# A change to a kernel

A Trainium2 kernel in Tile for eight cores. Each change is traced through the code before it is run; then its result is given, and at the end why.

## The inputs

From the reference program:

~~~python
kernel_name = 'mk_conv_preact_d1_conv_nchw512_a931c7'
_drawn_inputs = setup_float32
def setup_float32(seed: int = 0):
    np.random.seed(seed)
    _w = jnp.asarray
    def _rec_inputs():
        import jax
        import jax.numpy as jnp
        _gk = jax.random.key(0)
        x = -7.109e-05 + 0.9999 * jax.random.normal(jax.random.fold_in(_gk, 1), (8, 512, 128, 128), jnp.float32)
        return x
    x = _rec_inputs()
    def _L0_conv_setup():
        import jax, jax.numpy as jnp
        import numpy as np
        GROUPS = 32
        C = 512
        CG = C // GROUPS
        B, H, W = (8, 128, 128)
        EPS = 1e-05
        def _gn(x, w, b):
            m = jnp.mean(x, axis=(2, 3), keepdims=True)
            v = jnp.mean((x - m) ** 2, axis=(2, 3), keepdims=True)
            xn = (x - m) * jax.lax.rsqrt(v + EPS)
            return xn * w[None, :, None, None] + b[None, :, None, None]
        def _conv1x1(x, w, b):
            return jnp.einsum('nchw,oc->nohw', x, w) + b[None, :, None, None]
        key = jax.random.key(0)
        ks = jax.random.split(key, 12)
        s = lambda k, shape: jax.random.normal(k, shape, dtype=jnp.float32) * 0.05
        return {'x': jax.random.normal(ks[0], (B, C, H, W), dtype=jnp.float32), 'w_cc': s(ks[1], (CG, 2 * CG)), 'b_cc': s(ks[2], (CG,)), 'gn1_w': jnp.ones((CG,), jnp.float32), 'gn1_b': jnp.zeros((CG,), jnp.float32), 'w_s1': s(ks[3], (CG, CG)), 'b_s1': s(ks[4], (CG,)), 'w_ph': s(ks[5], (CG, CG)), 'b_ph': s(ks[6], (CG,)), 'w_pw': s(ks[7], (CG, CG)), 'b_pw': s(ks[8], (CG,)), 'w_s3': s(ks[9], (CG, CG, 3, 3)), 'b_s3': s(ks[10], (CG,)), 'gn2_w': jnp.ones((CG,), jnp.float32), 'gn2_b': jnp.zeros((CG,), jnp.float32)}
    _L0_conv_all = _L0_conv_setup()
    _L0_conv_in = {k: v for k, v in _L0_conv_all.items() if k in ('w_cc', 'b_cc', 'gn1_w', 'gn1_b', 'w_s1', 'b_s1', 'w_ph', 'b_ph', 'w_pw', 'b_pw', 'w_s3', 'b_s3', 'gn2_w', 'gn2_b', )}
    del _L0_conv_all
    return {
        "x": x,
        "L0_conv_w_cc": _L0_conv_in["w_cc"],
        "L0_conv_b_cc": _L0_conv_in["b_cc"],
        "L0_conv_gn1_w": _L0_conv_in["gn1_w"],
        "L0_conv_gn1_b": _L0_conv_in["gn1_b"],
        "L0_conv_w_s1": _L0_conv_in["w_s1"],
        "L0_conv_b_s1": _L0_conv_in["b_s1"],
        "L0_conv_w_ph": _L0_conv_in["w_ph"],
        "L0_conv_b_ph": _L0_conv_in["b_ph"],
        "L0_conv_w_pw": _L0_conv_in["w_pw"],
        "L0_conv_b_pw": _L0_conv_in["b_pw"],
        "L0_conv_w_s3": _L0_conv_in["w_s3"],
        "L0_conv_b_s3": _L0_conv_in["b_s3"],
        "L0_conv_gn2_w": _L0_conv_in["gn2_w"],
        "L0_conv_gn2_b": _L0_conv_in["gn2_b"],
    }
def setup_float32(seed=0):
    import zlib
    import numpy as np
    out = dict(_drawn_inputs(seed))
    spreads = {'L0_conv_gn1_w': (1.0, 0.2),
     'L0_conv_gn1_b': (0.0, 0.8),
     'L0_conv_gn2_w': (1.0, 0.6),
     'L0_conv_gn2_b': (0.0, 0.8)}
    factors = {'L0_conv_w_s1': 22.983,
     'L0_conv_b_s1': 8.0,
     'L0_conv_w_ph': 8.0,
     'L0_conv_b_ph': 8.0,
     'L0_conv_w_pw': 8.0,
     'L0_conv_b_pw': 8.0,
     'L0_conv_b_s3': 64.0}
    for name, (base, spread) in spreads.items():
        noise = np.random.default_rng([zlib.crc32(name.encode()), seed]).standard_normal(out[name].shape)
        drawn = base * np.exp(spread * noise) if base else spread * noise
        out[name] = jnp.asarray(drawn.astype(out[name].dtype))
    for name, factor in factors.items():
        out[name] = (out[name] * factor).astype(out[name].dtype)
    return out
def setup_inputs():
    return {k: jnp.asarray(v).astype(jnp.bfloat16) for k, v in setup_float32(0).items()}
~~~

## The kernel

This version passes the check below.

~~~python
import numpy as np
from concourse import mybir
import concourse.bass as bass
from concourse.replica_groups import get_dma_mask_from_physical, logical_to_physical_core_id
BF = mybir.dt.bfloat16
F32 = mybir.dt.float32
ALU = mybir.AluOpType
ACTF = mybir.ActivationFunctionType
AX = mybir.AxisListType
STEPS = 36
ROOT = 4
SPLIT = 2
SLOTS = 4
GROUPS = 256
NPIX = 16384
EPS = 1e-5
assert 7 * STEPS + ROOT == GROUPS
def input_shard_spec():
    return {}
def _low_bit(mask):
    return mask & -mask
def _tables():
    p = np.arange(128)
    rb, c = p // 16, p % 16
    same = (rb[:, None] == np.arange(8)[None, :]).astype(np.float32)
    dn = (rb[:, None] + 1 == np.arange(8)[None, :]).astype(np.float32)
    up = (rb[:, None] - 1 == np.arange(8)[None, :]).astype(np.float32)
    mask = np.concatenate([same, dn, up], 1)
    avg_all = np.full((128, 128), 1.0 / (128 * 2048), np.float32)
    avg_ch = (c[:, None] == c[None, :]).astype(np.float32) / 8.0
    rep = np.zeros((128, 128), np.float32)
    rep[:16] = (np.arange(16)[:, None] == c[None, :])
    return np.concatenate([mask, avg_all, avg_ch, rep], 1).astype(np.float32)
def kernel(tc, ins, outs):
    nc = tc.nc
    x, out = ins["x"], outs[0]
    xv = x[:, :, :, :].rearrange("b (g c) (s r q) w -> (b g) r c s (q w)", c=16, r=8, q=2)
    ov = out[:, :, :, :].rearrange("b (g c) (s r q) w -> (b g) r c s (q w)", c=16, r=8, q=2)
    pid_sp = nc.sync.partition_id()
    pid_act = nc.scalar.partition_id()
    order_dep = mybir.DependencyInfo(mybir.DependencyClass.NoSync, mybir.DependencyReason.DATA)
    sync_dep = mybir.DependencyInfo(mybir.DependencyClass.Sync, mybir.DependencyReason.DATA)
    tab = nc.inline_tensor(_tables(), "tab")
    from contextlib import ExitStack
    with ExitStack() as es:
        const = es.enter_context(tc.tile_pool(name="const", bufs=1))
        work = es.enter_context(tc.tile_pool(name="work", bufs=2))
        small = es.enter_context(tc.tile_pool(name="small", bufs=4))
        ypool = es.enter_context(tc.tile_pool(name="yp", bufs=3, space=bass.MemoryType.PSUM))
        ppool = es.enter_context(tc.tile_pool(name="pp", bufs=1, space=bass.MemoryType.PSUM))
        qpool = es.enter_context(tc.tile_pool(name="pq", bufs=1, space=bass.MemoryType.PSUM))
        NX = 7
        stores = []
        xts = [const.tile([128, 16, 128], BF, name=f"xt{i}") for i in range(NX)]
        def load(k):
            xt = xts[k % NX]
            src = xv[bass.ds((pid_act * STEPS + (ROOT - 1 - k + GROUPS)) % GROUPS, 1)]
            d = nc.scalar.dma_start(out=xt[:].rearrange("p (s q) w -> p s (q w)", q=2), in_=src.rearrange("g r c s f -> (g r) c s f"),
                                **({"cond": (pid_act != 0)} if k >= ROOT else {}))
            if stores:
                tc.add_manual_dep(d.ins, stores[-1].ins.name, order_dep, reason="a semaphore of the loads holds no store back")
        def flat(t):
            return t[:].rearrange("p h w -> p (h w)")
        def mat(ap):
            return ap.rearrange("p r o -> p (r o)")
        warmup = const.tile([128, 512], BF, name="warmup")
        nc.vector.memset(warmup[:], 0.0)
        for t in xts[ROOT:]:
            nc.vector.memset(t[:], 0.0)
        def param(n):
            return ins["L0_conv_" + n]
        wT = const.tile([16, 2, 16], BF, name="wT")
        w1 = const.tile([16, 16], BF, name="w1")
        nc.sync.dma_start(out=w1[:], in_=param("w_s1")[:, :])
        nc.sync.dma_start(out=wT[:, 0], in_=param("w_ph")[:, :].rearrange("o j -> j o"))
        nc.sync.dma_start(out=wT[:, 1], in_=param("w_pw")[:, :].rearrange("o j -> j o"))
        b1 = const.tile([16, 1], BF, name="b1")
        nc.gpsimd.dma_start(out=b1[:], in_=param("b_s1")[:].rearrange("(c o) -> c o", o=1))
        vb = const.tile([128, 5], BF, name="vb")
        for i, n in enumerate(["b_ph", "b_pw", "gn1_b", "gn2_w", "gn2_b"]):
            nc.gpsimd.dma_start(out=vb[:, i:i + 1], in_=param(n)[:].rearrange("(r c o) -> r c o", r=1, o=1).to_broadcast([8, 16, 1]))
        w3c = const.tile([16, 16, 9], BF, name="w3c")
        nc.sync.dma_start(out=w3c[:], in_=param("w_s3")[:, :, :, :].rearrange("o c a b -> c o (a b)"))
        T = const.tile([128, 24 + 3 * 128], F32, name="T")
        nc.sync.dma_start(out=T[:], in_=tab[:, :])
        mask, avg_all, avg_ch = T[:, 0:24], T[:, 24:152], T[:, 152:280]
        w3b = const.tile([128, 16, 9], BF, name="w3b")
        rep = const.tile([16, 128], BF, name="rep")
        mhalf = const.tile([128, 1], F32, name="mhalf")
        nc.vector.memset(mhalf[:], -0.5)
        epst = const.tile([128, 2], F32, name="epst")
        nc.vector.memset(epst[:, 0:1], 0.0)
        nc.vector.memset(epst[:, 1:2], EPS)
        warm = const.tile([128, 1], F32, name="warm")
        w1r = const.tile([16, 8, 16], BF, name="w1r")
        wTr = const.tile([16, 2, 8, 16], BF, name="wTr")
        comp = const.tile([128, 34], F32, name="comp")
        vec = const.tile([128, 5], F32, name="vec")
        whc = const.tile([128, 32], F32, name="whc")
        wh = const.tile([128, 8, 16], BF, name="wh")
        ww = const.tile([128, 8, 16], BF, name="ww")
        pb = const.tile([128, 2], F32, name="pb")
        cw = const.tile([128, 1], F32, name="cw")
        gn2w, gn2b = vec[:, 3:4], vec[:, 4:5]
        def gate_weights_mm():
            nc.vector.tensor_copy(w1r[:], w1[:].rearrange("k (r c) -> k r c", r=1).to_broadcast([16, 8, 16]))
            nc.vector.tensor_copy(wTr[:], wT[:].rearrange("k s (r o) -> k s r o", r=1).to_broadcast([16, 2, 8, 16]))
            pc = qpool.tile([128, 512], F32, name="pq")
            nc.tensor.matmul(pc[:, 0:32], mat(w1r[:]), wT[:].rearrange("k s o -> k (s o)"), start=True, stop=True)
            for s in range(2):
                nc.tensor.matmul(pc[:, 32 + s:33 + s], mat(wTr[:, s]), b1[:], start=True, stop=True)
            nc.vector.tensor_copy(rep[:], T[0:16, 280:408])
            nc.tensor.matmul(pc[:, 64:208], rep[:], w3c[:].rearrange("c o t -> c (o t)"), start=True, stop=True)
            return pc
        def gate_weights(pc):
            nc.vector.tensor_copy(comp[:], pc[:, 0:34])
            nc.vector.tensor_scalar(whc[:], comp[:, 0:32], 1.0 / 128, None, ALU.mult)
            nc.vector.tensor_copy(ww[:], whc[:, 16:32].rearrange("p (r o) -> p r o", r=1).to_broadcast([128, 8, 16]))
            same3 = mask[:, 0:8].rearrange("p (r o) -> p r o", o=1).to_broadcast([128, 8, 16])
            nc.vector.tensor_tensor(wh[:], whc[:, 0:16].rearrange("p (r o) -> p r o", r=1).to_broadcast([128, 8, 16]), same3, ALU.mult)
        def biases():
            nc.vector.tensor_copy(vec[:], vb[:])
            nc.vector.tensor_tensor(pb[:], comp[:, 32:34], vec[:, 0:2], ALU.add)
        def channel_weight():
            nc.scalar.activation(cw[:], vec[:, 2:3], ACTF.Sigmoid)
        wown = const.tile([128, 3, 8, 16], BF, name="wown")
        wadj = [const.tile([128, 3, 8, 16], BF, name=f"wadj{q}") for q in range(2)]
        wcor = [const.tile([128, 3, 2, 16], BF, name=f"wcor{q}") for q in range(2)]
        t1 = [const.tile([128, 3, 8, 16], BF, name=f"t1{q}") for q in range(2)]
        t2 = [const.tile([128, 3, 8, 16], BF, name=f"t2{q}") for q in range(2)]
        def taps(a, n):
            return w3b[:, :, 3 * a:3 * a + 3].rearrange("p (r o) b -> p b r o", r=1).to_broadcast([128, 3, n, 16])
        def band(i):
            return mask[:, 8 * i:8 * i + 8].rearrange("p (b r o) -> p b r o", b=1, o=1).to_broadcast([128, 3, 8, 16])
        def conv_weights(pc):
            nc.vector.tensor_copy(w3b[:].rearrange("p o t -> p (o t)"), pc[:, 64:208])
            nc.vector.tensor_tensor(wown[:], taps(1, 8), band(0), ALU.mult)
        def conv_weights_adjacent(eng, q):
            eng.tensor_tensor(t1[q][:], taps(2 - 2 * q, 8), band(0), ALU.mult)
            eng.tensor_tensor(t2[q][:], taps(2 * q, 8), band(1 + q), ALU.mult)
            eng.tensor_tensor(wadj[q][:], t1[q][:], t2[q][:], ALU.add)
            eng.memset(wcor[q][:], 0.0)
            eng.tensor_tensor(wcor[q][:, :, q:q + 1, :], taps(2 * q, 1),
                              mask[:, 7 - 7 * q:8 - 7 * q].rearrange("p (b r o) -> p b r o", b=1, r=1).to_broadcast([128, 3, 1, 16]), ALU.mult)
        def warm_pe(n):
            y = ypool.tile([128, 2, 4, 128], F32, name="y")
            for _ in range(n):
                nc.tensor.matmul(y[:, 0], warmup[:, 0:128], warmup[:], start=True, stop=True)
        NSX = 2
        sxs = [const.tile([128, 16, 132], BF, name=f"sx{i}") for i in range(NSX)]
        for t in sxs:
            nc.vector.memset(t[:, :, 0:2], 0.0)
            nc.vector.memset(t[:, :, 130:132], 0.0)
        slots = [[const.tile([128, 2048], BF, name=f"slot{i}_{r}") for r in range(7)] for i in range(SLOTS)]
        all_slots = [t[:] for s in slots for t in s]
        cc = es.enter_context(tc.collective(replica_groups=[list(range(8))], shared_outs=all_slots, sems=SLOTS * 8 + 1 + 7 * SPLIT))
        recv = [cc.sems[7 * i:7 * i + 7] for i in range(SLOTS)]
        cred = cc.sems[7 * SLOTS:8 * SLOTS]
        sig = cc.sems[8 * SLOTS]
        early = [cc.sems[8 * SLOTS + 1 + 7 * i:8 * SLOTS + 8 + 7 * i] for i in range(SPLIT)]
        def half(ap, h):
            return ap.rearrange("p (a b q) w -> p b a q w", b=2, q=2)[:, h]
        def fhalf(ap, h):
            return ap.rearrange("p (a b f) -> p b a f", a=4, b=2)[:, h]
        def block(ap, h):
            return ap[:, 1024 * h:1024 * h + 1024]
        def plane(ap, h, q):
            return ap.rearrange("p (a b q) w -> p b q a w", b=2, q=2)[:, h, q]
        def store(i, tile_ap, h=None):
            if h is None:
                dst, src = ov[i], tile_ap.rearrange("p (s f) -> p s f", s=8)
            else:
                dst, src = ov[i].rearrange("r c (a b) f -> r b c a f", b=2)[:, h], block(tile_ap, h).rearrange("p (a f) -> p a f", a=4)
            d = nc.sync.dma_start(out=dst, in_=src, cond=(pid_sp == 0))
            if len(stores) >= 4:
                tc.add_manual_dep(d.ins, stores[-4].ins.name, sync_dep, reason="keep the queues short for the signals")
            stores.append(d)
        class Group:
            def __init__(self, k):
                self.x = xts[k % NX]
        live = [Group(k) for k in range(STEPS)]
        def halve(k):
            g = live[k]
            g.h1 = work.tile([128, 16, 64], F32, name="h1", bufs=1)
            (nc.gpsimd if k else nc.vector).tensor_tensor(g.h1[:], g.x[:, :, 0:64], g.x[:, :, 64:128], ALU.add)
        def square(k):
            g = live[k]
            g.st = small.tile([128, 2], F32, name="st")
            junk = work.tile([128, 2048], BF, name="junk", bufs=1)
            nc.scalar.activation(junk[:], flat(g.x), ACTF.Square, accum_out=g.st[:, 1:2])
        def rowsum(k):
            g = live[k]
            g.rows = small.tile([128, 16], F32, name="rows")
            nc.vector.tensor_reduce(g.rows[:], g.h1[:], AX.X, ALU.add)
            nc.vector.tensor_reduce(g.st[:, 0:1], g.rows[:], AX.X, ALU.add)
        def stats_mm(k, pp):
            g = live[k]
            g.pp = pp
            nc.tensor.matmul(pp[:, 144:146], avg_all, g.st[:], start=True, stop=True)
        def stats_var(k):
            g = live[k]
            g.me = small.tile([128, 2], F32, name="me")
            nc.vector.tensor_tensor(g.me[:], g.pp[:, 144:146], epst[:], ALU.add)
            var = small.tile([128, 1], F32, name="var")
            nc.vector.scalar_tensor_tensor(var[:], g.me[:, 0:1], g.me[:, 0:1], g.me[:, 1:2], ALU.mult, ALU.subtract, reverse1=True)
            g.rs = small.tile([128, 1], F32, name="rs")
            nc.gpsimd.tensor_tensor(g.rs[:], var[:], mhalf[:], ALU.pow)
            g.m128 = small.tile([128, 1], F32, name="m128")
            nc.vector.tensor_scalar(g.m128[:], g.me[:, 0:1], 128.0, None, ALU.mult)
        def normalise(k):
            g = live[k]
            g.xn = work.tile([128, 16, 128], BF, name="xn")
            nc.vector.tensor_scalar(flat(g.xn), flat(g.x), g.me[:, 0:1], g.rs[:], ALU.subtract, ALU.mult)
        def normalise_rows(k):
            g = live[k]
            g.rowsn = small.tile([128, 16], BF, name="rowsn")
            nc.vector.tensor_scalar(g.rowsn[:], g.rows[:], g.m128[:], g.rs[:], ALU.subtract, ALU.mult)
        def gate_mm(k, pp):
            g = live[k]
            g.pg = pp
            for j in range(16):
                nc.tensor.matmul(pp[:, 0:128], mat(ww[:]), g.xn[:, j, :], start=(j == 0), stop=(j == 15))
            nc.tensor.matmul(pp[:, 128:144], mat(wh[:]), g.rowsn[:], start=True, stop=True)
        def gates(k):
            g = live[k]
            g.pw = small.tile([128, 128], BF, name="pw")
            nc.scalar.activation(g.pw[:], g.pg[:, 0:128], ACTF.Sigmoid, bias=pb[:, 1:2])
            g.ph = small.tile([128, 16, 2], BF, name="ph")
            nc.scalar.activation(g.ph[:], g.pg[:, 128:144].rearrange("p (h t) -> p h t", t=1).to_broadcast([128, 16, 2]),
                                 ACTF.Sigmoid, bias=pb[:, 0:1])
        def gate_w(k, h=None):
            g = live[k]
            if not h:
                g.sx1 = work.tile([128, 16, 128], BF, name="sx1", bufs=1)
            if h is None:
                nc.vector.tensor_tensor(g.sx1[:], g.xn[:], g.pw[:].rearrange("p (r w) -> p r w", r=1).to_broadcast([128, 16, 128]), ALU.mult)
            else:
                nc.vector.tensor_tensor(half(g.sx1[:], h), half(g.xn[:], h),
                                        g.pw[:].rearrange("p (a q w) -> p a q w", a=1, q=1).to_broadcast([128, 4, 2, 128]), ALU.mult)
        def gate_h(k, h=None):
            g = live[k]
            g.sx = sxs[k % NSX]
            for q in [slice(0, 16)] if h is None else [slice(2 * h + q, 16, 4) for q in range(2)]:
                n = 16 if h is None else 4
                nc.vector.tensor_tensor(g.sx[:, q, 2:130].rearrange("p h (w t) -> p h w t", t=2),
                                        g.sx1[:, q, :].rearrange("p h (w t) -> p h w t", t=2),
                                        g.ph[:, q, :].rearrange("p h (w t) -> p h w t", w=1).to_broadcast([128, n, 64, 2]), ALU.mult)
        def weigh(k):
            g = live[k]
            g.xc = work.tile([128, 16, 128], BF, name="xc")
            nc.scalar.activation(flat(g.xc), flat(g.xn), ACTF.Identity, scale=cw[:])
        def mains(k, h):
            g = live[k]
            if h == 0:
                g.y = []
                g.bst = small.tile([128, 4, 6], F32, name="bst")
            y = ypool.tile([128, 2, 4, 128], F32, name="y")
            g.y.append(y)
            for i in range(2):
                for q in range(2):
                    src, W = (plane(g.sx[:], h, 1 - q), wadj[q]) if i else (plane(g.sx[:], h, q), wown)
                    for b in range(3):
                        nc.tensor.matmul(y[:, q], mat(W[:, b]), src[:, :, 1 + b:129 + b], start=(i == 0 and b == 0), stop=(i == 1 and b == 2))
                        yield
        def corners(k, h):
            g = live[k]
            y = g.y[h]
            for b in range(3):
                for q in range(2):
                    src = plane(g.sx[:], 1 - h, 1 - q)
                    n = 4 if q != h else 3
                    o, i = (4 - n, 0) if q == 0 else (0, 4 - n)
                    K = slice(96, 128) if q == 0 else slice(0, 32)
                    M = slice(0, 32) if q == 0 else slice(96, 128)
                    nc.tensor.matmul(y[M, q, o:o + n, :], wcor[q][K, b].rearrange("p r o -> p (r o)"),
                                     src[K, i:i + n, 1 + b:129 + b], start=False, stop=True, skip_group_check=True)
        def conv_stats(k, h):
            g = live[k]
            for q in range(2):
                nc.vector.bn_stats(g.bst[:, 2 * h + q, :], g.y[h][:, q].rearrange("p s w -> p (s w)"))
        def conv_aggr(k):
            g = live[k]
            g.mv = small.tile([128, 2], F32, name="mv")
            nc.vector.bn_aggr(g.mv[:], g.bst[:].rearrange("p a b -> p (a b)"))
            nc.vector.scalar_tensor_tensor(g.mv[:, 1:2], g.mv[:, 0:1], g.mv[:, 0:1], g.mv[:, 1:2], ALU.mult, ALU.add)
        def conv_mm(k):
            g = live[k]
            g.pq = qpool.tile([128, 512], F32, name="pq")
            nc.tensor.matmul(g.pq[:, 0:2], avg_ch, g.mv[:], start=True, stop=True)
        def conv_scale(k):
            g = live[k]
            me2 = small.tile([128, 2], F32, name="me2")
            nc.vector.tensor_tensor(me2[:], g.pq[:, 0:2], epst[:], ALU.add)
            var2 = small.tile([128, 1], F32, name="var2")
            nc.vector.scalar_tensor_tensor(var2[:], me2[:, 0:1], me2[:, 0:1], me2[:, 1:2], ALU.mult, ALU.subtract, reverse1=True)
            rs2 = small.tile([128, 1], F32, name="rs2")
            nc.gpsimd.tensor_tensor(rs2[:], var2[:], mhalf[:], ALU.pow)
            g.me2, g.rs2 = me2, rs2
        def conv_shift(k):
            g = live[k]
            g.a2 = small.tile([128, 1], F32, name="a2")
            nc.vector.tensor_scalar(g.a2[:], g.rs2[:], gn2w, None, ALU.mult)
            g.b2 = small.tile([128, 1], F32, name="b2")
            nc.vector.scalar_tensor_tensor(g.b2[:], g.me2[:, 0:1], g.a2[:], gn2b, ALU.mult, ALU.subtract, reverse1=True)
        def spatial(k, h):
            g = live[k]
            if h == 0:
                g.s = work.tile([128, 16, 128], BF, name="s")
                g.res = work.tile([128, 2048], BF, name="res")
            nc.scalar.activation(half(g.s[:], h).rearrange("p a q w -> p q a w"), g.y[h][:], ACTF.Sigmoid, bias=g.b2[:], scale=g.a2[:])
        def product(k, h):
            g = live[k]
            nc.vector.tensor_tensor(fhalf(flat(g.s), h), fhalf(flat(g.s), h), fhalf(flat(g.xc), h), ALU.mult)
        def residual(k, h):
            g = live[k]
            out = fhalf(g.res[:], h) if k >= SPLIT else block(g.res[:], h).rearrange("p (a f) -> p a f", a=4)
            (nc.gpsimd if k >= SPLIT else nc.vector).tensor_tensor(out, fhalf(flat(g.s), h), fhalf(flat(g.x), h), ALU.add)
        def send(k, h=None):
            res = live[k].res
            sk = slots[k % SLOTS]
            sems = early[k] if h == 0 else recv[k % SLOTS]
            def part(t):
                return t[:] if h is None else block(t[:], h)
            for arm in tc.SwitchCoreId([mybir.EngineType.Pool], n=128):
                rank = arm.logical % 8
                root = arm.logical - rank
                rp = logical_to_physical_core_id(root)
                if rank:
                    if k >= SLOTS:
                        cc.wait_inc(cred[k % SLOTS], 1, block_collective=True)
                    cc.remote_dma(part(sk[rank - 1]), part(res), remote_sem=sems[rank - 1], pid=rp % 8,
                                  routing_id=arm.pa.rid, dma_engine_mask=get_dma_mask_from_physical(int(arm), rp))
                else:
                    peers = [logical_to_physical_core_id(root + r) for r in range(1, 8)]
                    if k == 0 and not h:
                        cc.wait_entry_barrier(synchronizes=all_slots)
                    if k > SLOTS:
                        cc.wait_inc(sig, 7, block_collective=True)
                    if k >= SLOTS:
                        for i, p in enumerate(peers):
                            cc.remote_sem_update(cred[k % SLOTS], pid=p % 8, routing_id=arm.pa.rid,
                                                 dma_engine_mask=_low_bit(get_dma_mask_from_physical(rp, p)),
                                                 release=[sk[i][:]], local_sem=sig)
                    if k == STEPS - 1:
                        cc.wait_inc(sig, 7, block_collective=True)
                    for i, p in enumerate(peers):
                        cc.wait_inc(sems[i], get_dma_mask_from_physical(p, rp).bit_count(), acquire=[part(sk[i])])
            if k < ROOT:
                store(ROOT - 1 - k, res[:], h)
            for r in range(7):
                store((r + 1) * STEPS + ROOT - 1 - k, sk[r][:], h)
        def step(k):
            def on(f, j, *args):
                if 0 <= j < STEPS:
                    f(j, *args)
            on(conv_stats, k - 1, 1)
            on(normalise_rows, k + 1)
            on(conv_aggr, k - 1)
            on(normalise, k + 1)
            on(weigh, k)
            on(square, k + 2)
            if k + NX - 3 < STEPS:
                load(k + NX - 3)
            m0 = mains(k, 0) if k < STEPS else iter(())
            for _ in range(8):
                next(m0, None)
            on(conv_mm, k - 1)
            for _ in m0:
                pass
            on(conv_scale, k - 1)
            on(rowsum, k + 2)
            on(conv_shift, k - 1)
            on(corners, k, 0)
            on(conv_stats, k, 0)
            pp = ppool.tile([128, 512], F32, name="pp") if k + 1 < STEPS else None
            on(gate_mm, k + 1, pp)
            on(stats_mm, k + 2, pp)
            on(spatial, k - 1, 0)
            on(gates, k + 1)
            on(spatial, k - 1, 1)
            on(halve, k + 3)
            on(product, k - 1, 0)
            if k <= SPLIT:
                on(residual, k - 1, 0)
                on(send, k - 1, 0)
                on(product, k - 1, 1)
                on(residual, k - 1, 1)
                on(send, k - 1, 1)
            on(stats_var, k + 2)
            on(gate_w, k + 1)
            if k > SPLIT:
                on(residual, k - 1, 0)
                on(product, k - 1, 1)
            on(gate_h, k + 1)
            if k < STEPS:
                for _ in mains(k, 1):
                    pass
            on(corners, k, 1)
            if k > SPLIT:
                on(residual, k - 1, 1)
                on(send, k - 1)
        def fill():
            load(0)
            load(1)
            nc.scalar.activation(warm[:], mhalf[:], ACTF.Sigmoid)
            warm_pe(12)
            halve(0)
            square(0)
            halve(1)
            load(2)
            square(1)
            pc = gate_weights_mm()
            warm_pe(4)
            rowsum(0)
            pp = ppool.tile([128, 512], F32, name="pp")
            stats_mm(0, pp)
            warm_pe(6)
            gate_weights(pc)
            stats_var(0)
            conv_weights(pc)
            conv_weights_adjacent(nc.gpsimd, 0)
            conv_weights_adjacent(nc.gpsimd, 1)
            normalise(0)
            normalise_rows(0)
            biases()
            pp = ppool.tile([128, 512], F32, name="pp")
            gate_mm(0, pp)
            load(3)
            gates(0)
            channel_weight()
            rowsum(1)
            stats_mm(1, pp)
            warm_pe(5)
            load(4)
            square(2)
            gate_w(0, 0)
            gate_h(0, 0)
            gate_w(0, 1)
            gate_h(0, 1)
            for _ in mains(0, 0):
                pass
            corners(0, 0)
            stats_var(1)
            normalise(1)
            normalise_rows(1)
            weigh(0)
            halve(2)
            m1 = mains(0, 1)
            for _ in range(6):
                next(m1)
            pp = ppool.tile([128, 512], F32, name="pp")
            gate_mm(1, pp)
            for _ in m1:
                pass
            conv_stats(0, 0)
            gates(1)
            rowsum(2)
            stats_mm(2, pp)
            corners(0, 1)
            gate_w(1)
            gate_h(1)
            stats_var(2)
            halve(3)
        E = mybir.EngineType
        with tc.manual_schedule(engines={E.PE, E.DVE, E.Activation, E.Pool}):
            fill()
            for k in range(1, STEPS + 1):
                step(k)
~~~

## The check

Each version is built for the chip and then run in the instruction-level simulator with its race detector on. The run must end, and the outputs must be finite and agree with the reference within bounds. A version can fail by a data race, a semaphore race, a deadlock, NaN or inf, wrong values, a read of memory that it has not written, or a refusal by the build. The simulator fills memory that was never written with NaN and refuses most reads of bytes that still belong to an earlier tile. Tile gives a tile its slot at its first write; tiles of one tag take their slots in the order in which the code first writes them, while other ready work may be reordered; a deadlock over slots is found when the kernel is built. The race detector takes semaphore waits and drains, with what follows from them, as order. Queue order serves between TensorE's matmuls and transposes, except in the row-tile case below; on another engine it does not order a compute instruction's write after an earlier compute instruction's read, whatever the distance. It also counts as data races, when nothing orders them, two engines on one PSUM bank and 32-partition quadrant, reads included; two matmuls from different row tiles of one tiling mode into one bank and quadrant; and two Pool instructions in which different Q7 cores both read or both write the same 16 partitions, the cores being counted from each operand's start partition. A wait on an engine's compute instruction covers its earlier compute instructions. Most reads of SBUF or PSUM bytes last written under another tensor's name are refused, padding included.

## Change 1, to the kernel above

~~~diff
--- before.py
+++ after.py
@@ -1,3 +1,4 @@
+import ml_dtypes
 import numpy as np
 from concourse import mybir
 import concourse.bass as bass
@@ -7,14 +8,13 @@
 ALU = mybir.AluOpType
 ACTF = mybir.ActivationFunctionType
 AX = mybir.AxisListType
-STEPS = 36
+STEPS = 10
 ROOT = 4
 SPLIT = 2
 SLOTS = 4
 GROUPS = 256
 NPIX = 16384
 EPS = 1e-5
-assert 7 * STEPS + ROOT == GROUPS
 def input_shard_spec():
     return {}
 def _low_bit(mask):
@@ -28,9 +28,8 @@
     mask = np.concatenate([same, dn, up], 1)
     avg_all = np.full((128, 128), 1.0 / (128 * 2048), np.float32)
     avg_ch = (c[:, None] == c[None, :]).astype(np.float32) / 8.0
-    rep = np.zeros((128, 128), np.float32)
-    rep[:16] = (np.arange(16)[:, None] == c[None, :])
-    return np.concatenate([mask, avg_all, avg_ch, rep], 1).astype(np.float32)
+    rep = (np.arange(16)[:, None] == c[None, :])
+    return mask, np.concatenate([avg_all, avg_ch], 1).astype(np.float32), rep.astype(ml_dtypes.bfloat16)
 def kernel(tc, ins, outs):
     nc = tc.nc
     x, out = ins["x"], outs[0]
@@ -40,7 +39,7 @@
     pid_act = nc.scalar.partition_id()
     order_dep = mybir.DependencyInfo(mybir.DependencyClass.NoSync, mybir.DependencyReason.DATA)
     sync_dep = mybir.DependencyInfo(mybir.DependencyClass.Sync, mybir.DependencyReason.DATA)
-    tab = nc.inline_tensor(_tables(), "tab")
+    tab_mask, tab_avg, tab_rep = [nc.inline_tensor(t, n) for t, n in zip(_tables(), ("tab_mask", "tab_avg", "tab_rep"))]
     from contextlib import ExitStack
     with ExitStack() as es:
         const = es.enter_context(tc.tile_pool(name="const", bufs=1))
@@ -49,14 +48,14 @@
         ypool = es.enter_context(tc.tile_pool(name="yp", bufs=3, space=bass.MemoryType.PSUM))
         ppool = es.enter_context(tc.tile_pool(name="pp", bufs=1, space=bass.MemoryType.PSUM))
         qpool = es.enter_context(tc.tile_pool(name="pq", bufs=1, space=bass.MemoryType.PSUM))
-        NX = 7
+        NX = 6
         stores = []
         xts = [const.tile([128, 16, 128], BF, name=f"xt{i}") for i in range(NX)]
         def load(k):
             xt = xts[k % NX]
             src = xv[bass.ds((pid_act * STEPS + (ROOT - 1 - k + GROUPS)) % GROUPS, 1)]
             d = nc.scalar.dma_start(out=xt[:].rearrange("p (s q) w -> p s (q w)", q=2), in_=src.rearrange("g r c s f -> (g r) c s f"),
-                                **({"cond": (pid_act != 0)} if k >= ROOT else {}))
+                                    **({"cond": (pid_act != 0)} if k >= NX else {}))
             if stores:
                 tc.add_manual_dep(d.ins, stores[-1].ins.name, order_dep, reason="a semaphore of the loads holds no store back")
         def flat(t):
@@ -65,27 +64,28 @@
             return ap.rearrange("p r o -> p (r o)")
         warmup = const.tile([128, 512], BF, name="warmup")
         nc.vector.memset(warmup[:], 0.0)
-        for t in xts[ROOT:]:
-            nc.vector.memset(t[:], 0.0)
         def param(n):
             return ins["L0_conv_" + n]
         wT = const.tile([16, 2, 16], BF, name="wT")
         w1 = const.tile([16, 16], BF, name="w1")
+        rep = const.tile([16, 128], BF, name="rep")
+        w3c = const.tile([16, 16, 9], BF, name="w3c")
+        mask = const.tile([128, 24], F32, name="mask")
+        avg = const.tile([128, 256], F32, name="avg")
+        nc.sync.dma_start(out=rep[:], in_=tab_rep[:, :])
+        nc.sync.dma_start(out=w3c[:], in_=param("w_s3")[:, :, :, :].rearrange("o c a b -> c o (a b)"))
+        nc.sync.dma_start(out=mask[:], in_=tab_mask[:, :])
         nc.sync.dma_start(out=w1[:], in_=param("w_s1")[:, :])
         nc.sync.dma_start(out=wT[:, 0], in_=param("w_ph")[:, :].rearrange("o j -> j o"))
         nc.sync.dma_start(out=wT[:, 1], in_=param("w_pw")[:, :].rearrange("o j -> j o"))
+        nc.sync.dma_start(out=avg[:], in_=tab_avg[:, :])
+        avg_all, avg_ch = avg[:, 0:128], avg[:, 128:256]
         b1 = const.tile([16, 1], BF, name="b1")
         nc.gpsimd.dma_start(out=b1[:], in_=param("b_s1")[:].rearrange("(c o) -> c o", o=1))
         vb = const.tile([128, 5], BF, name="vb")
         for i, n in enumerate(["b_ph", "b_pw", "gn1_b", "gn2_w", "gn2_b"]):
             nc.gpsimd.dma_start(out=vb[:, i:i + 1], in_=param(n)[:].rearrange("(r c o) -> r c o", r=1, o=1).to_broadcast([8, 16, 1]))
-        w3c = const.tile([16, 16, 9], BF, name="w3c")
-        nc.sync.dma_start(out=w3c[:], in_=param("w_s3")[:, :, :, :].rearrange("o c a b -> c o (a b)"))
-        T = const.tile([128, 24 + 3 * 128], F32, name="T")
-        nc.sync.dma_start(out=T[:], in_=tab[:, :])
-        mask, avg_all, avg_ch = T[:, 0:24], T[:, 24:152], T[:, 152:280]
         w3b = const.tile([128, 16, 9], BF, name="w3b")
-        rep = const.tile([16, 128], BF, name="rep")
         mhalf = const.tile([128, 1], F32, name="mhalf")
         nc.vector.memset(mhalf[:], -0.5)
         epst = const.tile([128, 2], F32, name="epst")
@@ -102,16 +102,15 @@
         pb = const.tile([128, 2], F32, name="pb")
         cw = const.tile([128, 1], F32, name="cw")
         gn2w, gn2b = vec[:, 3:4], vec[:, 4:5]
-        def gate_weights_mm():
+        def conv_weights_mm(pc):
+            nc.tensor.matmul(pc[:, 64:208], rep[:], w3c[:].rearrange("c o t -> c (o t)"), start=True, stop=True)
+        def gate_weights_repeat():
             nc.vector.tensor_copy(w1r[:], w1[:].rearrange("k (r c) -> k r c", r=1).to_broadcast([16, 8, 16]))
             nc.vector.tensor_copy(wTr[:], wT[:].rearrange("k s (r o) -> k s r o", r=1).to_broadcast([16, 2, 8, 16]))
-            pc = qpool.tile([128, 512], F32, name="pq")
+        def gate_weights_mm(pc):
             nc.tensor.matmul(pc[:, 0:32], mat(w1r[:]), wT[:].rearrange("k s o -> k (s o)"), start=True, stop=True)
             for s in range(2):
                 nc.tensor.matmul(pc[:, 32 + s:33 + s], mat(wTr[:, s]), b1[:], start=True, stop=True)
-            nc.vector.tensor_copy(rep[:], T[0:16, 280:408])
-            nc.tensor.matmul(pc[:, 64:208], rep[:], w3c[:].rearrange("c o t -> c (o t)"), start=True, stop=True)
-            return pc
         def gate_weights(pc):
             nc.vector.tensor_copy(comp[:], pc[:, 0:34])
             nc.vector.tensor_scalar(whc[:], comp[:, 0:32], 1.0 / 128, None, ALU.mult)
@@ -181,8 +180,8 @@
         live = [Group(k) for k in range(STEPS)]
         def halve(k):
             g = live[k]
-            g.h1 = work.tile([128, 16, 64], F32, name="h1", bufs=1)
-            (nc.gpsimd if k else nc.vector).tensor_tensor(g.h1[:], g.x[:, :, 0:64], g.x[:, :, 64:128], ALU.add)
+            g.h1 = work.tile([128, 16, 64], F32, name="h1", bufs=2)
+            (nc.gpsimd if k > 1 else nc.vector).tensor_tensor(g.h1[:], g.x[:, :, 0:64], g.x[:, :, 64:128], ALU.add)
         def square(k):
             g = live[k]
             g.st = small.tile([128, 2], F32, name="st")
@@ -314,7 +313,7 @@
         def residual(k, h):
             g = live[k]
             out = fhalf(g.res[:], h) if k >= SPLIT else block(g.res[:], h).rearrange("p (a f) -> p a f", a=4)
-            (nc.gpsimd if k >= SPLIT else nc.vector).tensor_tensor(out, fhalf(flat(g.s), h), fhalf(flat(g.x), h), ALU.add)
+            (nc.gpsimd if k >= SPLIT or h and k else nc.vector).tensor_tensor(out, fhalf(flat(g.s), h), fhalf(flat(g.x), h), ALU.add)
         def send(k, h=None):
             res = live[k].res
             sk = slots[k % SLOTS]
@@ -345,124 +344,170 @@
                         cc.wait_inc(sig, 7, block_collective=True)
                     for i, p in enumerate(peers):
                         cc.wait_inc(sems[i], get_dma_mask_from_physical(p, rp).bit_count(), acquire=[part(sk[i])])
-            if k < ROOT:
-                store(ROOT - 1 - k, res[:], h)
+            own = k < ROOT and (ROOT - 1 - k, res[:], h)
+            if own and 0 < k < SPLIT:
+                store(*own)
             for r in range(7):
                 store((r + 1) * STEPS + ROOT - 1 - k, sk[r][:], h)
+            if own and k >= SPLIT:
+                store(*own)
         def step(k):
             def on(f, j, *args):
                 if 0 <= j < STEPS:
                     f(j, *args)
             on(conv_stats, k - 1, 1)
-            on(normalise_rows, k + 1)
+            if k > 2:
+                on(normalise_rows, k + 1)
             on(conv_aggr, k - 1)
-            on(normalise, k + 1)
             on(weigh, k)
             on(square, k + 2)
-            if k + NX - 3 < STEPS:
+            if NX <= k + NX - 3 < STEPS:
                 load(k + NX - 3)
             m0 = mains(k, 0) if k < STEPS else iter(())
-            for _ in range(8):
+            for i in range(12):
+                if i == 4 and k == 2:
+                    stats_mm(3, live[2].pp)
+                if i == 6:
+                    on(conv_mm, k - 1)
                 next(m0, None)
-            on(conv_mm, k - 1)
-            for _ in m0:
-                pass
+            next(m0, None)
             on(conv_scale, k - 1)
+            if k == 2:
+                stats_var(3)
+            on(normalise, k + 1)
+            if k == 2:
+                normalise_rows(3)
+            on(conv_shift, k - 1)
             on(rowsum, k + 2)
-            on(conv_shift, k - 1)
             on(corners, k, 0)
+            on(spatial, k - 1, 0)
+            on(spatial, k - 1, 1)
+            on(product, k - 1, 0)
+            on(residual, k - 1, 0)
+            if k <= SPLIT:
+                on(send, k - 1, 0)
             on(conv_stats, k, 0)
             pp = ppool.tile([128, 512], F32, name="pp") if k + 1 < STEPS else None
             on(gate_mm, k + 1, pp)
             on(stats_mm, k + 2, pp)
-            on(spatial, k - 1, 0)
             on(gates, k + 1)
-            on(spatial, k - 1, 1)
+            on(product, k - 1, 1)
+            on(residual, k - 1, 1)
+            on(gate_w, k + 1)
+            on(stats_var, k + 2)
+            on(gate_h, k + 1)
+            on(send, k - 1, *((1,) if k <= SPLIT else ()))
             on(halve, k + 3)
-            on(product, k - 1, 0)
-            if k <= SPLIT:
-                on(residual, k - 1, 0)
-                on(send, k - 1, 0)
-                on(product, k - 1, 1)
-                on(residual, k - 1, 1)
-                on(send, k - 1, 1)
-            on(stats_var, k + 2)
-            on(gate_w, k + 1)
-            if k > SPLIT:
-                on(residual, k - 1, 0)
-                on(product, k - 1, 1)
-            on(gate_h, k + 1)
             if k < STEPS:
                 for _ in mains(k, 1):
                     pass
             on(corners, k, 1)
-            if k > SPLIT:
-                on(residual, k - 1, 1)
-                on(send, k - 1)
         def fill():
             load(0)
+            nc.scalar.activation(warm[:], mhalf[:], ACTF.Sigmoid)
             load(1)
-            nc.scalar.activation(warm[:], mhalf[:], ACTF.Sigmoid)
-            warm_pe(12)
+            pc = qpool.tile([128, 512], F32, name="pq")
+            warm_pe(5)
+            conv_weights_mm(pc)
+            conv_weights(pc)
+            conv_weights_adjacent(nc.gpsimd, 0)
+            warm_pe(11)
             halve(0)
             square(0)
-            halve(1)
             load(2)
-            square(1)
-            pc = gate_weights_mm()
-            warm_pe(4)
             rowsum(0)
+            gate_weights_repeat()
             pp = ppool.tile([128, 512], F32, name="pp")
             stats_mm(0, pp)
+            gate_weights_mm(pc)
             warm_pe(6)
+            stats_var(0)
             gate_weights(pc)
-            stats_var(0)
-            conv_weights(pc)
-            conv_weights_adjacent(nc.gpsimd, 0)
             conv_weights_adjacent(nc.gpsimd, 1)
             normalise(0)
             normalise_rows(0)
             biases()
+            square(1)
+            load(3)
+            load(4)
             pp = ppool.tile([128, 512], F32, name="pp")
             gate_mm(0, pp)
-            load(3)
+            halve(1)
             gates(0)
             channel_weight()
+            warm_pe(6)
+            gate_w(0, 0)
+            gate_h(0, 0)
+            weigh(0)
+            m0 = mains(0, 0)
+            for _ in range(8):
+                next(m0)
             rowsum(1)
             stats_mm(1, pp)
-            warm_pe(5)
-            load(4)
-            square(2)
-            gate_w(0, 0)
-            gate_h(0, 0)
+            for _ in m0:
+                pass
             gate_w(0, 1)
             gate_h(0, 1)
-            for _ in mains(0, 0):
-                pass
+            halve(2)
+            stats_var(1)
+            square(2)
+            load(5)
             corners(0, 0)
-            stats_var(1)
+            m1 = mains(0, 1)
+            for _ in range(4):
+                next(m1)
             normalise(1)
             normalise_rows(1)
-            weigh(0)
-            halve(2)
-            m1 = mains(0, 1)
-            for _ in range(6):
-                next(m1)
+            weigh(1)
+            conv_stats(0, 0)
             pp = ppool.tile([128, 512], F32, name="pp")
             gate_mm(1, pp)
             for _ in m1:
                 pass
-            conv_stats(0, 0)
+            corners(0, 1)
+            rowsum(2)
             gates(1)
-            rowsum(2)
+            gate_w(1)
+            halve(3)
+            square(3)
+            return pp
+        def first_step(pp):
+            conv_stats(0, 1)
+            conv_aggr(0)
+            conv_mm(0)
             stats_mm(2, pp)
-            corners(0, 1)
-            gate_w(1)
-            gate_h(1)
+            gate_h(1, 0)
+            conv_scale(0)
             stats_var(2)
-            halve(3)
+            gate_h(1, 1)
+            conv_shift(0)
+            for _ in mains(1, 0):
+                pass
+            normalise(2)
+            normalise_rows(2)
+            spatial(0, 0)
+            spatial(0, 1)
+            corners(1, 0)
+            for h in range(2):
+                product(0, h)
+                residual(0, h)
+                store(ROOT - 1, live[0].res[:], h)
+            halve(4)
+            for h in range(2):
+                send(0, h)
+            conv_stats(1, 0)
+            pp = ppool.tile([128, 512], F32, name="pp")
+            gate_mm(2, pp)
+            gates(2)
+            for _ in mains(1, 1):
+                pass
+            gate_w(2)
+            gate_h(2)
+            rowsum(3)
+            corners(1, 1)
         E = mybir.EngineType
         with tc.manual_schedule(engines={E.PE, E.DVE, E.Activation, E.Pool}):
-            fill()
-            for k in range(1, STEPS + 1):
+            first_step(fill())
+            for k in range(2, STEPS + 1):
                 step(k)
+ONLY=list(range(4+7*10))
~~~

### Trace

1. Hunks in order.
- Head: imports `ml_dtypes`, sets `STEPS` to 10, drops the assert that the groups total 256; the file's end adds `ONLY=list(range(4+7*10))`.
- `_tables`: one f32 table becomes three: mask, the two averaging matrices, and a bf16 `rep` of [16,128].
- `NX` goes from 7 to 6; the load's `cond` starts at `k >= NX`; the zeroing of `xts[ROOT:]` goes.
- Parameter DMAs are reordered; tile `T` is replaced by `mask`, `avg` and a DMA-filled `rep`.
- `gate_weights_mm` is split into three functions around a `pc` passed in (tag "pq").
- `h1` gets `bufs=2`; `halve(1)` moves to DVE.
- `residual(1, 1)` moves to Pool; `send` stores the own group after the peers for k >= 2, and not at all for k = 0.
- `step` is reordered, with special cases at k = 2; `fill` is reordered and returns `pp`; a new `first_step` takes the place of `step(1)`. These touch tags "pp", "pq", "y", "h1", "st", "xn" and "xc".

2. Group cover. The load index is `(pid_act * STEPS + (ROOT - 1 - k + GROUPS)) % GROUPS`. Core 1 takes groups 13 down to 4, core 7 takes 73 down to 64, core 0 takes 3 to 0. That makes 74 groups, matching the 74 entries of `ONLY`. No printed line uses `ONLY`; how the check treats groups 74 to 255 is not shown.

3. Is any `xt` read unwritten on core 0? Loads 0 to 5 have no condition, because `cond` is passed only `if k >= NX`, and they fill all six tiles. On core 0, k = 4 reads group 255 and k = 5 group 254, both in range. Later skipped loads leave old finite data there. The removed memset is covered.

4. Does `NX = 6` overwrite an x still in use? `load(k + 3)` at step k replaces the x of group k - 3, whose last reader `residual(k - 3)` stands in step k - 2 (in `first_step` for group 0). The guard `NX <= k + NX - 3 < STEPS` issues loads 6 to 9 at steps 3 to 6; loads 0 to 5 are in `fill`. None is missing or doubled.

5. New constants. `rep` is bf16 [16,128] from `rep.astype(ml_dtypes.bfloat16)`, so its sync DMA does not cast. It is the stationary operand of `conv_weights_mm`, with K = 16 matching `w3c`. `mask[:]` is DMAed before `conv_weights` reads `band(0)`. `avg` supplies columns 0:128 and 128:256, matching the concatenation. Every new name has a writer before its first reader.

6. Space. `h1` adds 16*64*4 = 4096 bytes per partition; the dropped `xt` frees 16*128*2 = 4096, and `T` (1632 bytes) becomes 96 + 1024. SBUF does not grow. PSUM holds "y" at 3 tiles of 4096 bytes, which is 6 banks, plus one bank each for "pp" and "pq": all 8 banks. "pp" therefore has exactly one slot.

7. `h1` order: halve 0, rowsum 0, halve 1, rowsum 1, halve 2, rowsum 2, halve 3, halve 4, rowsum 3, then in step 2 rowsum 4 and halve 5. With two slots, halve 4 reuses that of group 2, already summed, and halve 5 reuses that of group 3, summed in `first_step`. This closes.

8. "pq": `pc` is last read by `conv_weights` and `gate_weights` in `fill`; the next tile is that of `conv_mm(0)` in `first_step`. "y": `mains(1, 0)` is the third live tile beside y(0,0) and y(0,1); `mains(1, 1)` comes after `spatial(0, 0)` and `spatial(0, 1)`. Both close.

9. Is the one-slot "pp" always finished with before its next tile is first written? By number:
- pp1: `stats_mm(0, pp)`, read by `stats_var(0)`.
- pp2: `gate_mm(0, pp)`, `stats_mm(1, pp)`, read by `gates(0)` and `stats_var(1)`. pp3's first write follows those on the page.
- pp3: `gate_mm(1, pp)`, read by `gates(1)`; `return pp` hands it to `first_step(fill())`, where `stats_mm(2, pp)` writes it and `stats_var(2)` reads it.
- pp4: made in `first_step` by `pp = ppool.tile(...)`, first written by `gate_mm(2, pp)`, read by `gates(2)`.

10. Step 2 contains `if i == 4 and k == 2: stats_mm(3, live[2].pp)`. Which tile is `live[2].pp`? `stats_mm` sets `g.pp = pp`, and `stats_mm(2, pp)` ran on pp3. `gate_mm` sets only `g.pg = pp`, so `gate_mm(2, pp)` left pp4 in `live[2].pg`. No other line assigns `.pp` of group 2. Hence `live[2].pp` is pp3, not pp4.

11. Consequence. pp3 has accessors in step 2: the matmul of `stats_mm(3, ...)` into columns 144:146, and the read in `stats_var(3)` through `g.pp`. Its release depends on all its accessors. pp4 needs the single slot at its first write, `gate_mm(2, pp)` in `first_step`, so that matmul waits for a release which follows `stats_mm(3)`.

12. Could the scheduler move `stats_mm(3)` ahead? Both are PE instructions, and `tc.manual_schedule(engines={E.PE, ...})` names PE, so that engine keeps the written order: `gate_mm(2)`, `mains(1, 1)`, `corners(1, 1)`, four matmuls of `mains(2, 0)`, then `stats_mm(3)`. Data adds another chain: `mains(2, 0)` reads `sx` of group 2, made by `gate_h(2)` from `gates(2)`, which reads pp4. The slot waits on `stats_mm(3)`, and `stats_mm(3)` stands behind the instruction waiting for the slot. The cycle is closed on every schedule.

13. Remaining places. `send(0, h)` has `own` set but does not store the own group, and `first_step` stores group 3 itself with `store(ROOT - 1, ...)`. `mains` yields 12 times; the loop of 12 and one extra `next` exhaust it. Credits start at k = 4 and `k == STEPS - 1` is 9, so the `sig` waits still follow the updates. The fourth `xn`, in `normalise(3)` at step 2, takes the slot of group 1, whose readers `gate_mm(1)`, `weigh(1)` and `gate_w(1)` stand in `fill`. No second fault shows.

14. Weighing. The one fault found is the late use of pp3 in step 2 with one "pp" slot; it does not depend on timing and is met while slots are allotted, before any simulated value exists. The forecast is a deadlock over the "pp" slot at build. A different refusal of the stale tile is a small remaining possibility.

Verdict before the run: it deadlocks (chance of passing: 4 in 100).

### Result

The version deadlocked.

~~~text
concourse.bass_interp.DeadlockException: Deadlock detected!
Tile pp_976 (needed by I-977, InstMatmult from kernel.py::221) is waiting for a slot of tag 'pp' (without tag= or offset=, a tile's tag is its name) of pool 'pp' (bufs=1); all of that tag's slots are held by pp_382.
If the tiles on a line above must be live at the same time, raise bufs= for their tag or give some of them another tag.
Core 0, ins I-978, InstMatmult from kernel.py::221 deadlocked waiting for instruction I-977, InstMatmult from kernel.py::221 to start in instruction I-978
Core 0, ins I-979, InstMatmult from kernel.py::221 deadlocked waiting for instruction I-978, InstMatmult from kernel.py::221 to start in instruction I-979
Core 0, ins I-987, InstMatmult from kernel.py::221 deadlocked waiting for instruction I-986, InstMatmult from kernels/tile_own_a
~~~

## Trying a fix

Steps 10 to 12 found it: pp_976 is pp4, I-977 the first matmul of `gate_mm(2, pp)`, and pp_382 is pp3, held for `stats_mm(3, live[2].pp)`. The tile meant is pp4, which `gate_mm` keeps as `live[2].pg`. The message is cut after I-986.

~~~diff
--- before.py
+++ after.py
@@ -367,5 +367,5 @@
             for i in range(12):
                 if i == 4 and k == 2:
-                    stats_mm(3, live[2].pp)
+                    stats_mm(3, live[2].pg)
                 if i == 6:
                     on(conv_mm, k - 1)
~~~

pp3 now ends with `stats_var(2)`, before `gate_mm(2, pp)`. pp4 takes the sums of group 3 in columns 144:146, clear of the gate columns 0:144, and its reads by `gates(2)` and `stats_var(3)` precede `gate_mm(3, pp)`. No space is added. The new bank sharing between `gates(2)` and `stats_mm(3)` is ordered by Tile. The tags h1, xn, y and res close on recount; a hidden race in the reordered sends is the remaining risk. Chance of passing: 88 in 100.

The patched version gave wrong values.

~~~text
AssertionError: relative error 8.431391e-01 > 2e-2
assert 0.8431391059642408 < 0.02
~~~

### A second try, on top of the first

The deadlock is gone and another fault shows; the first cause held. The message gives a relative error of 8.431391e-01 against 2e-2. Line `STEPS = 10` makes core 0 store groups 0 to 3 and `store((r + 1) * STEPS + ROOT - 1 - k, ...)` only groups 4 to 73: 74 of 256. The other 182 are never written. If they count as zero and groups weigh alike, the error is sqrt(182/256) = 0.8432, the printed value to three places, so the 74 stored groups are likely right. `ONLY` evidently did not narrow the comparison, and the change dropped the assert that caught this. A repair has to cover all groups: 7 * 36 + 4 = 256. `STEPS` feeds both the load and store indices, so it is the place; the assert returns and the unused list goes.

~~~diff
--- before.py
+++ after.py
@@ -9,5 +9,5 @@
 ACTF = mybir.ActivationFunctionType
 AX = mybir.AxisListType
-STEPS = 10
+STEPS = 36
 ROOT = 4
 SPLIT = 2
@@ -16,4 +16,5 @@
 NPIX = 16384
 EPS = 1e-5
+assert 7 * STEPS + ROOT == GROUPS
 def input_shard_spec():
     return {}
@@ -511,3 +512,2 @@
             for k in range(2, STEPS + 1):
                 step(k)
-ONLY=list(range(4+7*10))
~~~

Peer cores r now take groups 36r + 3 down to 36r - 32, which with 0 to 3 on core 0 cover 0 to 255 once each. Tiles, semaphores and space do not depend on `STEPS`. Steps 3 to 9 already ran the steady body, credits and reuse of all six x tiles included; longer runs repeat it. The error's closeness to sqrt(182/256) speaks against wrong values among the 74 groups. A race in the longer run remains possible. Chance of passing: 90 in 100.

The patched version passed the check.

The run passes: one attribute name cures the slot cycle, and `STEPS = 36` cures the missing groups, giving up the change's ten-step size. The assert and the `ONLY` removal were not tested alone, and the patched version was not run on a chip. The second forecast's "reuse of all six x tiles included" is false: with ten steps, loads 6 to 9 reused four tiles, `xts[0]` to `xts[3]`.

## Why change 1 failed

Two rules decide the case. From the code and the check's text: a tile needs its tag's slot at its first write, and one slot cannot hold two live tiles. The kernel before the change was protected because `on(stats_mm, k + 2, pp)` always used the tile just made.

The second rule comes from the code and the second run: the indices of the stores have to cover every group that the comparison counts. The assert `7 * STEPS + ROOT == GROUPS` protected this before the change.

On a chip. The build stops while the instructions are being ordered, so no program exists and nothing reaches a chip.

The trace in hindsight. Steps 10 to 12 decided the first failure: step 10 resolved `live[2].pp` to the older tile, and step 12 placed `stats_mm(3)` behind `gate_mm(2)` on an engine whose order is kept. The recount of the 74 groups, `h1` slots, bytes, PSUM banks and the 12 yields agrees with the code.

Step 2 left open how the check treats groups 74 to 255 with `STEPS = 10`. The first try's run points to an answer: its error fits a comparison over all 256 groups, and with `STEPS = 36` the patched version passes. So step 13's "No second fault shows" did not hold; the missing groups were that second fault, hidden because the build stopped first.

The slot clearances in steps 4, 7 and 8 and the order of sends in step 13 were run only in the two patched versions: the first ended with wrong values, the second passed.

To carry over. When a reordering moves an accumulation or statistics matmul to a tile reached through a stored attribute, find which tile that attribute last held. With one slot on the tag, confirm that no use of that tile has to wait for the next tile's first write, through the kept engine order or through data. When a change drops an assert on coverage, count the outputs it guarded before clearing the rest.
